# A change to a kernel

A Trainium2 kernel in Tile. Each change is traced through the code before it is run; then its result is given, and at the end why.

## The inputs

From the reference program:

~~~python
kernel_name = 'mk_conv_seq_d1_conv_nchw512_3e84c6'
def setup_inputs(seed: int = 0):
    np.random.seed(seed)
    _w = jnp.asarray
    def _rec_inputs():
        import jax
        import jax.numpy as jnp
        _gk = jax.random.key(seed)
        x = -0.0001732 + 1 * jax.random.normal(jax.random.fold_in(_gk, 1), (4, 512, 48, 48), jnp.float32)
        return x
    x = _rec_inputs()
    def _L0_conv_setup():
        import math
        import jax, jax.numpy as jnp
        import numpy as np
        EPS = 1e-05
        NUM_GROUPS = 32
        def _group_norm(x, scale, bias):
            b, c, h, w = x.shape
            xr = x.reshape(b, NUM_GROUPS, c // NUM_GROUPS, h, w)
            mean = xr.mean(axis=(2, 3, 4), keepdims=True)
            var = xr.var(axis=(2, 3, 4), keepdims=True)
            xn = ((xr - mean) * jax.lax.rsqrt(var + EPS)).reshape(b, c, h, w)
            return xn * scale[None, :, None, None] + bias[None, :, None, None]
        key = jax.random.key(seed)
        ks = jax.random.split(key, 4)
        B, C, H, W = (4, 512, 48, 48)
        return {'x': jax.random.normal(ks[0], (B, C, H, W), dtype=jnp.float32), 'gn_scale': jnp.ones((C,), dtype=jnp.float32), 'gn_bias': jnp.zeros((C,), dtype=jnp.float32), 'qkv_w': jax.random.normal(ks[1], (3 * C, C), dtype=jnp.float32) * (1.0 / math.sqrt(C)), 'qkv_b': jnp.zeros((3 * C,), dtype=jnp.float32), 'proj_w': jax.random.normal(ks[2], (C, C), dtype=jnp.float32) * (1.0 / math.sqrt(C)), 'proj_b': jnp.zeros((C,), dtype=jnp.float32), 'num_heads': 8}
    _L0_conv_all = _L0_conv_setup()
    _L0_conv_in = {k: v for k, v in _L0_conv_all.items() if k in ('gn_scale', 'gn_bias', 'qkv_w', 'qkv_b', 'proj_w', 'proj_b', )}
    del _L0_conv_all
    return {
        "x": x,
        "L0_conv_gn_scale": _L0_conv_in["gn_scale"],
        "L0_conv_gn_bias": _L0_conv_in["gn_bias"],
        "L0_conv_qkv_w": _L0_conv_in["qkv_w"],
        "L0_conv_qkv_b": _L0_conv_in["qkv_b"],
        "L0_conv_proj_w": _L0_conv_in["proj_w"],
        "L0_conv_proj_b": _L0_conv_in["proj_b"],
    }
~~~

## The kernel

This version passes the check below. Parts that the changes do not touch are left out, as marked.

~~~python
import math
from collections import deque
from contextlib import ExitStack
import numpy as np
import concourse.bass as bass
import concourse.tile as tile
from concourse import mybir
from concourse._compat import with_exitstack
from concourse.masks import make_identity
F32 = mybir.dt.float32
F32R = mybir.dt.float32r
F16 = mybir.dt.float16
I32 = mybir.dt.int32
AF = mybir.ActivationFunctionType
ALU = mybir.AluOpType
AX = mybir.AxisListType
PSUM = bass.MemoryType.PSUM
DRAM = bass.MemoryType.DRAM
B, C, T = 4, 512, 48 * 48
HEADS, D = 8, 64
GROUP = C // 32
EPS = 1e-5
P = 128
NC = C // P
NPAIR = HEADS // 2
NG = B * NPAIR
NT = T // P
SCALE = float(np.float16(1.0 / math.sqrt(math.sqrt(D))))
BURST = 3
BEHIND = 2
LAG = 2
GTB = 384
GNB = T // GTB
GTPB = GTB // P
QB = 512
QBLOCKS = [(o, min(QB, T - o)) for o in range(0, T, QB)]
NQ = len(QBLOCKS)
SUM_MIN, SUM_MAX = 256.0, 60000.0
# ... lines 39 to 50 left out
):
    nc = tc.nc
    const = ctx.enter_context(tc.tile_pool(name="const", bufs=1))
    xpool = ctx.enter_context(tc.tile_pool(name="xpool", bufs=2))
    blkp = ctx.enter_context(tc.tile_pool(name="blkp", bufs=2))
    apool = ctx.enter_context(tc.tile_pool(name="apool", bufs=5))
    ppool = ctx.enter_context(tc.tile_pool(name="ppool", bufs=4))
    work = ctx.enter_context(tc.tile_pool(name="work", bufs=2))
    ps_s = ctx.enter_context(tc.tile_pool(name="ps_s", bufs=2, space=PSUM))
    ps_av = ctx.enter_context(tc.tile_pool(name="ps_av", bufs=1, space=PSUM))
    ps_m = ctx.enter_context(tc.tile_pool(name="ps_m", bufs=2, space=PSUM))
    ps_w = ctx.enter_context(tc.tile_pool(name="ps_w", bufs=1, space=PSUM))
    def load_x(b):
        chunks = []
        for c in range(NC):
            t = xpool.tile([P, T], F32, tag=f"x{c}", name=f"x_{b}_{c}")
            for h in range(2):
                cols = bass.ts(h, T // 2)
                nc.sync.dma_start(t[:, cols], x[b, bass.ts(c, P), cols])
            chunks.append(t)
        return chunks
    xs = {0: load_x(0)}
    gsc = const.tile([P, NC], F32, name="gsc")
    gbi = const.tile([P, NC], F32, name="gbi")
    bqkv = const.tile([P, 3 * NC], F32, name="bqkv")
    bproj = const.tile([P, NC], F32, name="bproj")
    wqkv = const.tile([P, NC, 3 * C], F32, name="wqkv")
    wproj = const.tile([P, NC, C], F32, name="wproj")
# ... lines 79 to 83 left out
        cols = bass.ts(part, C)
# ... lines 85 to 88 left out
    ident = const.tile([P, P], F16, name="ident")
    make_identity(nc, ident)
    gmat = const.tile([P, P // GROUP, GROUP], F32, name="gmat")
# ... lines 92 to 103 left out
    mhalf = const.tile([P, NC], F32, name="mhalf")
    nc.gpsimd.memset(mhalf, -0.5)
    bqk = const.tile([P, 2 * NC], F32, name="bqk")
    nc.vector.tensor_scalar(bqk, bqkv[:, : 2 * NC], SCALE, None, ALU.mult)
    kq = []
    for s in range(2):
        ke = const.tile([P, T], F16, name=f"ke{s}")
        ko = const.tile([P, T], F16, name=f"ko{s}")
        qe = const.tile([P, T], F16, name=f"qe{s}")
        qo = const.tile([P, T], F16, name=f"qo{s}")
        vv = const.tile([P, NT, 2, D + 1], F16, name=f"vv{s}")
# ... lines 115 to 120 left out
    sums = []
    for s in range(2):
        t = const.tile([P, GTB], F32, name=f"sums{s}")
# ... lines 124 to 126 left out
    def norm_items(b):
        mv = work.tile([P, NC, 2], F32, tag="mv", name=f"mv_{b}")
        items = []
        def chunk(c):
            st = work.tile([P, GNB, 6], F32, tag="st", name=f"st_{b}_{c}")
            for j in range(GNB):
                nc.vector.bn_stats(st[:, j, :], xs[b][c][:, bass.ts(j, GTB)])
            nc.vector.bn_aggr(mv[:, c, :], st.rearrange("p j s -> p (j s)"))
        def finish():
            pm = ps_w.tile([P, NC], F32, tag="pw", name=f"gmean_{b}")
            nc.tensor.matmul(pm, gmat2, mv[:, :, 0], start=True, stop=True)
            mean = work.tile([P, NC], F32, tag="gmean", name=f"mean_{b}")
            nc.vector.tensor_copy(mean, pm)
            dev = work.tile([P, NC], F32, tag="gdev", name=f"dev_{b}")
            nc.vector.tensor_tensor(dev, mv[:, :, 0], mean, ALU.subtract)
            dev2 = work.tile([P, NC], F32, tag="gdev2", name=f"dev2_{b}")
            nc.vector.tensor_tensor(dev2, dev, dev, ALU.mult)
            var = work.tile([P, NC], F32, tag="gvar", name=f"var_{b}")
            nc.vector.tensor_tensor(var, mv[:, :, 1], dev2, ALU.add)
            pv = ps_w.tile([P, NC], F32, tag="pw", name=f"gvar_{b}")
            nc.tensor.matmul(pv, gmat2, var, start=True, stop=True)
            veps = work.tile([P, NC], F32, tag="veps", name=f"veps_{b}")
            nc.vector.tensor_scalar(veps, pv, EPS, None, ALU.add)
            rstd = work.tile([P, NC], F32, tag="rstd", name=f"rstd_{b}")
            nc.gpsimd.tensor_tensor(rstd, veps, mhalf, ALU.pow)
            ga = work.tile([P, NC], F32, tag="ga", name=f"ga_{b}")
            nc.vector.tensor_tensor(ga, rstd, gsc, ALU.mult)
            mga = work.tile([P, NC], F32, tag="mga", name=f"mga_{b}")
            nc.vector.tensor_tensor(mga, mean, ga, ALU.mult)
            gb = work.tile([P, NC], F32, tag="gb", name=f"gb_{b}")
# ... lines 157 to 162 left out
    def pair_items(g):
        b, pr = divmod(g, NPAIR)
        ke, ko, qe, qo, vv = kq[g % 2]
        hn, pw = {}, {}
        items = []
        def load_hn(key, j):
            t = blkp.tile([P, NC, GTB], F32, tag="blk", name=f"hn_{g}_{key}")
# ... lines 170 to 180 left out
        def mm(part, key, c, name):
            if c == 0:
                pw[name] = ps_w.tile([P, GTB], F32, tag="pw", name=f"{name}_{g}")
            o = part * C + pr * P
            nc.tensor.matmul(
                pw[name],
                wqkv[:, c, o : o + P],
                hn[key][:, c, :],
                start=(c == 0),
                stop=(c == NC - 1),
            )
        def project(part, key, name, done):
            for c in range(NC):
                def one(c=c):
                    mm(part, key, c, name)
                    if c == NC - 1:
                        done(pw[name])
                items.append((0.64, one))
        def put_qk(part, j, even, odd):
            def done(ps):
                col = part * NPAIR + pr
                for lo, t in ((0, even), (D, odd)):
                    nc.scalar.activation(
                        t[lo : lo + D, bass.ts(j, GTB)],
                        ps[lo : lo + D, :],
                        AF.Identity,
                        bias=bqk[lo : lo + D, col : col + 1],
                        scale=SCALE,
                    )
            return done
        def put_v(j):
            def done(ps):
                vt = work.tile([P, GTB], F16, tag="vt", name=f"vt_{g}_{j}")
                col = 2 * NPAIR + pr
                nc.scalar.activation(vt, ps, AF.Identity, bias=bqkv[:, col : col + 1])
                pt = ps_w.tile([P, GTPB, 2, D], F16, tag="pw", name=f"vtr_{g}_{j}")
                for i in range(GTPB):
                    nc.tensor.transpose(
                        pt[:, i, :, :].rearrange("p h d -> p (h d)"),
                        vt[:, bass.ts(i, P)],
                        ident,
                    )
                nc.vector.tensor_copy(vv[:, bass.ts(j, GTPB), :, 0:D], pt)
            return done
        def max_tile(j, i, s, mx):
            t0 = (j * GTPB + i) * P
            for h, (q, k) in enumerate(((qe, ke), (qo, ko))):
                lo = h * D
                pm = ps_m.tile([P, GTB], F32, tag="pm", name=f"pm_{g}_{j}_{i}_{s}_{h}")
                nc.tensor.matmul(
                    pm,
                    q[lo : lo + D, t0 : t0 + P],
                    k[lo : lo + D, bass.ts(s, GTB)],
                    start=True,
                    stop=True,
                )
                nc.vector.tensor_reduce(mx[:, h, i, s : s + 1], pm, AX.X, ALU.max)
        def put_max(j, mx):
            nm = work.tile([P, 2, GTPB], F32, tag="nm", name=f"nm_{g}_{j}")
            nc.vector.tensor_reduce(nm, mx, AX.X, ALU.max, negate=True)
            hl = work.tile([P, 2, GTPB, 2], F16, tag="hl", name=f"hl_{g}_{j}")
            nc.vector.tensor_copy(hl[:, :, :, 0], nm)
            nc.vector.tensor_tensor(hl[:, :, :, 1], nm, hl[:, :, :, 0], ALU.subtract)
            pt = ps_w.tile([P, GTB], F32, tag="pw", name=f"mt_{g}_{j}")
            for h, (lo, q) in enumerate(((D, qe), (0, qo))):
                for i in range(GTPB):
                    nc.tensor.matmul(
                        pt[lo : lo + 2, bass.ts(i, P)],
                        hl[:, h, i, :],
                        ident,
                        start=True,
                        stop=True,
                    )
                nc.scalar.copy(q[lo : lo + 2, bass.ts(j, GTB)], pt[lo : lo + 2, :])
        for j in range(GNB):
            items.append((0.0, lambda j=j: load_hn(("k", j), j)))
            project(1, ("k", j), f"k{j}", put_qk(1, j, ke, ko))
        for j in range(GNB):
# ... lines 259 to 262 left out
            def new_mx(j=j, mx=mx):
                mx[0] = work.tile([P, 2, GTPB, GNB], F32, tag="mx", name=f"mx_{g}_{j}")
# ... lines 265 to 274 left out
    def proj_items(b, j):
        cols = bass.ts(j, GTB)
        at, pw = {}, {}
        def load():
            at[0] = blkp.tile([P, NC, GTB], F32, tag="blk", name=f"a32_{b}_{j}")
            for c in range(NC):
                nc.gpsimd.tensor_copy(at[0][:, c, :], atts[b * NPAIR + c][:, cols])
        def one(o, c):
            if c == 0:
                pw[o] = ps_w.tile([P, GTB], F32, tag="pw", name=f"pr_{b}_{j}_{o}")
            nc.tensor.matmul(
                pw[o],
                wproj[:, c, bass.ts(o, P)],
                at[0][:, c, :],
                start=(c == 0),
                stop=(c == NC - 1),
            )
            if c == NC - 1:
                xt = xs[b][o][:, cols]
                nc.vector.scalar_tensor_tensor(
                    xt, pw[o], bproj[:, o : o + 1], xt, ALU.add, ALU.add
                )
                nc.sync.dma_start(out[b, bass.ts(o, P), cols], xt)
        items = [(0.0, load)]
        for o in range(NC):
            for c in range(NC):
                items.append((0.64, lambda o=o, c=c: one(o, c)))
        return items
    def attend(g, items):
        ke, ko, qe, qo, vv = kq[g % 2]
        heads = ((ke, qe, D + 2), (ko, qo, P))
        att = apool.tile([P, T], F16, tag="att", name=f"att_{g}")
        atts[g] = att
        steps = [(j, h, s) for j in range(GNB) for h in range(2) for s in range(NT // 2)]
        total = sum(w for w, _ in items) or 1.0
        done, nxt = 0.0, 0
        pt, av, avs = {}, {}, {}
        def scores(k):
            j, h, s = steps[k]
            kk, qq, rows = heads[h]
            ps = ps_s.tile([P, 2, 512], F32, tag="ps", name=f"ps_{g}_{k}")
            for i in range(2):
                nc.tensor.matmul(
                    ps[:, i, :GTB],
                    kk[0:rows, bass.ts(2 * s + i, P)],
                    qq[0:rows, bass.ts(j, GTB)],
                    start=True,
                    stop=True,
                )
            pt[k] = ppool.tile([P, 2, GTB], F16, tag="p", name=f"p_{g}_{k}")
            nc.scalar.activation(pt[k], ps[:, :, :GTB], AF.Exp)
        def values(k):
            j, h, s = steps[k]
            if s == 0:
                av[0] = ps_av.tile([D + 1, GTB], F32, tag="av", name=f"av_{g}_{j}_{h}")
            for i in range(2):
                nc.tensor.matmul(
                    av[0],
                    vv[:, 2 * s + i, h, :],
                    pt[k][:, i, :],
                    start=(s == 0 and i == 0),
                    stop=(s == NT // 2 - 1 and i == 1),
                )
            del pt[k]
            if s < NT // 2 - 1:
                return
            if h == 0:
                avs[j] = work.tile([P, GTB], F32, tag="avs", bufs=3, name=f"avs_{g}_{j}")
# ... lines 343 to 348 left out
            inv = work.tile([P, GTB], F32, tag="inv", name=f"inv_{g}_{j}")
            nc.vector.reciprocal(inv[0:97, :], sm[0:97, :])
            for jj in (j - 1, j):
                r = 64 * (jj % 2)
                ib = work.tile([P, GTB], F32, tag="ib", name=f"ib_{g}_{jj}")
                nc.gpsimd.partition_broadcast(ib, inv[r + 32 : r + 33, :], P)
                nc.gpsimd.partition_broadcast(ib[0:D, :], inv[r : r + 1, :], D)
                nc.gpsimd.tensor_tensor(
                    att[:, bass.ts(jj, GTB)], avs[jj], ib, ALU.mult
                )
        n = len(steps)
        for k in range(n + LAG):
            if k < n:
                scores(k)
            share = total * (k + 1) / (n - 4)
            while nxt < len(items) and done <= share:
                w, run = items[nxt]
                run()
                done += w
                nxt += 1
            if k >= LAG:
                values(k - LAG)
        while nxt < len(items):
            items[nxt][1]()
            nxt += 1
    def merged(items, at_block):
        found = []
        for it in items:
            if it[0] == "block":
                found += at_block(it[1])
            else:
                found.append(it)
        return found
    nothing = lambda j: []
    for _, run in norm_items(0) + merged(pair_items(0), nothing):
        run()
    last = B * NPAIR - 1
    for g in range(last + 1):
        b, pr = divmod(g, NPAIR)
        items = []
        if pr == 1 and b + 1 < B:
            xs[b + 1] = load_x(b + 1)
        if pr == 2 and b + 1 < B:
            items += norm_items(b + 1)
        if g < last:
            at_block = nothing
            if pr == 0 and b > 0:
                at_block = lambda j, b=b: proj_items(b - 1, j)
            items += merged(pair_items(g + 1), at_block)
        attend(g, items)
    for j in range(GNB):
        for _, run in proj_items(B - 1, j):
# ... lines 401 to 414 left out
):
    nc = tc.nc
    RES = NC
    const = ctx.enter_context(tc.tile_pool(name="const", bufs=1))
    xpool = ctx.enter_context(tc.tile_pool(name="xpool", bufs=1))
    qkp = ctx.enter_context(tc.tile_pool(name="qkp", bufs=3))
    vpool = ctx.enter_context(tc.tile_pool(name="vpool", bufs=1))
    apool = ctx.enter_context(tc.tile_pool(name="apool", bufs=2 * NPAIR - 1))
    ppool = ctx.enter_context(tc.tile_pool(name="ppool", bufs=3))
    work = ctx.enter_context(tc.tile_pool(name="work", bufs=2))
    small = ctx.enter_context(tc.tile_pool(name="small", bufs=2))
    dram = ctx.enter_context(tc.tile_pool(name="dram", bufs=4, space=DRAM))
    ps_s = ctx.enter_context(tc.tile_pool(name="ps_s", bufs=3, space=PSUM))
    ps_av = ctx.enter_context(tc.tile_pool(name="ps_av", bufs=1, space=PSUM))
    ps_w = ctx.enter_context(tc.tile_pool(name="ps_w", bufs=1, space=PSUM))
    hn = {}
    SPARE = {(1, 2): lambda c: ("res", RES), (1, 3): lambda c: (f"a32_{c}", 1)}
    def load_x(b, j, c, engine):
        o, n = QBLOCKS[j]
        name = f"x_{b}_{c}_{j}"
        if (b, j) in SPARE:
            tag, bufs = SPARE[b, j](c)
            t = work.tile([P, n], F32, tag=tag, bufs=bufs, name=name)
        else:
            t = xpool.tile([P, n], F32, tag=f"x{c}_{j}", name=name)
        engine.dma_start(t, x[b, bass.ts(c, P), o : o + n])
        hn[b, c, j] = t
    def load_block(b, j):
        for c in range(NC):
            load_x(b, j, c, nc.sync)
    gsc = const.tile([P, NC], F32, name="gsc")
    gbi = const.tile([P, NC], F32, name="gbi")
    bqkv = const.tile([P, 3 * NC], F32, name="bqkv")
    bproj = const.tile([P, NC], F32, name="bproj")
    wqkv = const.tile([P, NC, 3 * C], F32, name="wqkv")
# ... lines 450 to 452 left out
    nc.gpsimd.dma_start(bproj, proj_b)
    def load_w(part, cols, engine):
        cols = slice(part * C + cols.start, part * C + cols.stop)
        engine.dma_start(
            wqkv[:, :, cols], qkv_wT[:, cols].rearrange("(c p) o -> p c o", p=P)
        )
    for c in range(NC):
        for j in range(NQ):
            load_x(0, j, c, nc.scalar if c == 0 and j % 2 else nc.sync)
        if c == 0:
            load_w(1, slice(0, P), nc.scalar)
            load_w(0, slice(0, P), nc.scalar)
    load_w(1, slice(P, C), nc.sync)
    load_w(0, slice(P, C), nc.sync)
    load_w(2, slice(0, C), nc.sync)
    bv = const.tile([P, C], F32, name="bv")
    brow = dram.tile([1, C], F32, tag="brow", bufs=1, name="brow")
    nc.sync.dma_start(
        brow.rearrange("a (n p) -> a n p", p=P),
        qkv_b[:, 2 * NC :].rearrange("p n -> n p").unsqueeze(0),
    )
    nc.sync.dma_start(bv, brow.to_broadcast((P, C)))
    whi = const.tile([P, NC, C], F32R, name="whi")
    wlo = const.tile([P, NC, C], F32R, name="wlo")
    wproj = {}
    def load_wproj(c):
        wproj[c] = work.tile([P, C], F32, tag="res", bufs=RES, name=f"wproj_{c}")
        nc.sync.dma_start(wproj[c], proj_wT[bass.ts(c, P), :])
    def split_wproj(c):
        w = wproj.pop(c)
        nc.vector.tensor_copy(whi[:, c, :], w)
        nc.vector.tensor_tensor(
            wlo[:, c, :], w, whi[:, c, :].bitcast(F32), ALU.subtract
        )
    mhalf = const.tile([P, 2], F32, name="mhalf")
    nc.gpsimd.memset(mhalf, -0.5)
    ones = const.tile([P, 1], F32, name="ones")
    nc.gpsimd.memset(ones, 1.0)
    ones16 = const.tile([P, D], F16, name="ones16")
    nc.gpsimd.memset(ones16, 1.0)
    fine = const.tile([P, 2 * QB // P], F32, name="fine")
    nc.gpsimd.memset(fine, 1.0)
    alone = [True]
    def chain_bank(name):
        if alone[0]:
            return ps_s.tile([P, 2, QB], F32, tag="ps", name=name)[:, 0, :]
        return ps_w.tile([P, QB], F32, tag="pw", name=name)
    def small_bank(name):
        return ps_w.tile([P, QB], F32, tag="pw", name=name)
    stat, coef, ab = {}, {}, {}
    ALL = range(NC)
    SQ = 32
    NGROUP = SQ // GROUP
    moments = const.tile([P, 3, SQ], F32, name="moments")
    nc.gpsimd.memset(moments, 1.0)
    def stats(b, j, c):
        if b not in stat:
            stat[b] = small.tile([P, NC, NQ, 6], F32, tag="st", bufs=1, name=f"st_{b}")
        nc.vector.bn_stats(stat[b][:, c, j, :], hn[b, c, j])
    def aggregate(b, chunks=ALL):
        for c in chunks:
            nc.vector.bn_aggr(
                moments[:, 1:, c], stat[b][:, c].rearrange("p j s -> p (j s)")
            )
    def small_tile(n, tag):
        return small.tile([P, n], F32, tag=tag, bufs=1, name=tag)
    def group_scale(b, chunks=ALL):
        turned = small_tile(SQ * 3, "turned")
        nc.vector.transpose(
            turned.rearrange("p (c s) -> p s c", s=3), moments
        )
        grouped = small_tile(NGROUP * 2, "grouped").rearrange("p (g s) -> p g s", s=2)
        for i in range(NGROUP):
            nc.vector.bn_aggr(grouped[:, i, :], turned[:, bass.ts(i, GROUP * 3)])
        veps = small_tile(NGROUP, "veps")
        nc.vector.tensor_scalar(veps, grouped[:, :, 1], EPS, None, ALU.add)
        rstd = small_tile(NGROUP, "rstd")
        nc.gpsimd.tensor_tensor(rstd, veps, mhalf, ALU.pow)
        both = small_tile(SQ * 2, "both").rearrange("p (s c) -> p s c", s=2)
        spread = both.rearrange("p s (g j) -> p s g j", g=NGROUP)
        nc.vector.tensor_copy(
            spread[:, 0], grouped[:, :, 0:1].to_broadcast((P, NGROUP, GROUP))
        )
        coef[b, chunks[0]] = both, spread, rstd
    def coefficients(b, chunks=ALL):
        both, spread, rstd = coef.pop((b, chunks[0]))
        nc.vector.tensor_copy(
            spread[:, 1], rstd.unsqueeze(2).to_broadcast((P, NGROUP, GROUP))
        )
        cols = small_tile(SQ * 2, "cols").rearrange("p (s c) -> p s c", s=2)
        nc.vector.transpose(cols, both)
        cs = slice(chunks[0], chunks[-1] + 1)
        ga, mga, gb = (
            small.tile([P, NC], F32, tag=f"{n}{chunks[0] % 2}", name=f"{n}_{b}")[:, cs]
            for n in ("ga", "mga", "gb")
        )
        nc.vector.tensor_tensor(ga, cols[:, 1, cs], gsc[:, cs], ALU.mult)
        nc.vector.tensor_tensor(mga, cols[:, 0, cs], ga, ALU.mult)
        nc.vector.tensor_tensor(gb, gbi[:, cs], mga, ALU.subtract)
        for i, c in enumerate(chunks):
            ab[b, c] = ga[:, i : i + 1], gb[:, i : i + 1]
    def norm(b, j, c):
        t = hn[b, c, j]
        ga, gb = ab[b, c]
        nc.vector.tensor_scalar(t, t, ga, gb, ALU.mult, ALU.add)
    def norm_chunk(b, c):
        ga, gb = ab[b, c]
        for j in range(NQ):
            t = hn[b, c, j]
            nc.scalar.activation(t, t, AF.Identity, bias=gb, scale=ga)
    def piece(us, run, first=False, last=False, when=None):
        return [us, run, first, last, when, 0, NG]
    def chain_pieces(us, one, steps):
        def run(chunks):
            for c in chunks:
                one(c)
        return [
            piece(us * len(chunks), lambda chunks=chunks: run(chunks), i == 0, last)
            for i, chunks in enumerate(steps)
            for last in (i == len(steps) - 1,)
        ]
    HALVES = (range(NC // 2), range(NC // 2, NC))
    WHOLE = (range(NC),)
    qk = {}
    def qk_steps(g, part, j, bank=None):
        b, pr = divmod(g, NPAIR)
        o, n = QBLOCKS[j]
        pw = {0: bank}
        def one(c):
            if g not in qk:
                qk[g] = [
                    qkp.tile([P, T], F16, tag=a, name=f"{a}_{g}") for a in ("q", "k")
                ]
            if c == 0 and bank is None:
                pw[0] = chain_bank(f"pqk_{g}_{part}_{j}")
            w0 = part * C + pr * P
            for lo in (0, D):
                nc.tensor.matmul(
                    pw[0][lo : lo + D, :n],
                    wqkv[:, c, w0 + lo : w0 + lo + D],
                    hn[b, c, j],
                    start=(c == 0),
                    stop=(c == NC - 1),
                )
            def evacuate():
                col = part * NPAIR + pr
                nc.vector.tensor_scalar(
                    qk[g][part][:, o : o + n],
                    pw[0][:, :n],
                    bqkv[:, col : col + 1],
                    SCALE,
                    ALU.add,
                    ALU.mult,
                )
            if bank is not None:
                return evacuate
            if c == NC - 1:
                evacuate()
        return one
    def qk_chain(g, part, j):
        n = QBLOCKS[j][1]
        steps = qk_steps(g, part, j)
        return chain_pieces(n / 600.0, steps, HALVES if n == QB else WHOLE)
    vv = {}
    def v_chain(b, half, i):
        cols = bass.ts(half, C // 2)
        pw = {}
        def one(a):
            if a == 0:
                if i == 0:
                    vv[b, half] = vpool.tile(
                        [P, NT, C // 2], F16, tag=f"v{half}", name=f"v{half}_{b}"
                    )
                pw[0] = chain_bank(f"pv_{b}_{half}_{i}").rearrange(
                    "p (a n) -> p a n", a=2
                )
            at = (i + a) * P % QB
            for c in range(NC):
                for lo in (0, D):
                    nc.tensor.matmul(
                        pw[0][lo : lo + D, a, :],
                        hn[b, c, i * P // QB][:, at + lo : at + lo + D],
                        wqkv[:, c, 2 * C + half * C // 2 :][:, : C // 2],
                        start=(c == 0),
                        stop=(c == NC - 1),
                    )
            if a == 1:
                nc.vector.tensor_tensor(
                    vv[b, half][:, i : i + 2, :],
                    pw[0],
                    bv[:, cols].unsqueeze(1).to_broadcast((P, 2, C // 2)),
                    ALU.add,
                )
        return chain_pieces(1.72, one, (range(1), range(1, 2)))
    now = [0]
    tasks, loads = deque(), deque()
    normed = {}
    atts, res, at32 = {}, {}, {}
    proj_list = [
        (j, range(m, m + QB // n))
        for j, (_, n) in enumerate(QBLOCKS)
        for m in range(0, NC, QB // n)
    ]
    def rows_of(dram_tensor, b, j, chunks):
        o, n = QBLOCKS[j]
        found = dram_tensor[b, chunks[0] * P : (chunks[-1] + 1) * P, o : o + n]
        return found.rearrange("(m p) n -> p m n", p=P)
    def residual(b, j, chunks):
        n = QBLOCKS[j][1]
        if in_two(b, j):
            tag = f"x{chunks[0]}_{(j - NQ + 2) % 3}"
            xt = xpool.tile([P, QB], F32, tag=tag, name=f"r_{b}_{j}_{chunks[0]}")
        else:
            xt = work.tile(
                [P, QB], F32, tag="res", bufs=RES, name=f"r_{b}_{j}_{chunks[0]}"
            )
        xt = xt.rearrange("p (m n) -> p m n", n=n)
        nc.sync.dma_start(xt, rows_of(x, b, j, chunks))
        res[b, j, chunks[0]] = xt
    def in_two(b, j):
        return b == B - 1 and j >= NQ - 3
    def left_over(b, j):
        return b == B - 1 and j >= NQ - 2
    def att32(b, j, pairs=range(NC)):
        o, n = QBLOCKS[j]
        for c in pairs:
            if left_over(b, j):
                t = xpool.tile([P, n], F32R, tag=f"x{c}_{j}", name=f"a32_{b}_{j}_{c}")
            else:
                t = work.tile(
                    [P, QB], F32R, tag=f"a32_{c}", bufs=1, name=f"a32_{b}_{j}_{c}"
                )
            at32[b, j, c] = t[:, :n]
            nc.scalar.copy(at32[b, j, c], atts[b * NPAIR + c][:, o : o + n])
    def proj_chain(b, j, m, ps, pairs=range(NC)):
        n = QBLOCKS[j][1]
        steps = [(c, w) for c in pairs for w in (whi, wlo)]
        for i, (c, w) in enumerate(steps):
            nc.tensor.matmul(
                ps[:, :n],
                w[:, c, bass.ts(m, P)],
                at32[b, j, c],
                start=(i == 0),
                stop=(i == len(steps) - 1),
            )
    FIRST, LAST = range(NC - 1), range(NC - 1, NC)
    def proj_run(b, j, chunks, pairs=range(NC), bank=None):
        n = QBLOCKS[j][1]
        if bank is None:
            bank = chain_bank(f"pr_{b}_{j}_{chunks[0]}")
        places = [bank[:, i * n : (i + 1) * n] for i in range(len(chunks))]
        for m, ps in zip(chunks, places):
            proj_chain(b, j, m, ps, pairs)
        xt = res[b, j, chunks[0]]
        def evacuate():
            if pairs == LAST:
                ps = bank[:, : len(chunks) * n].rearrange("p (m n) -> p m n", n=n)
                nc.vector.tensor_tensor(xt, ps, xt, ALU.add)
            else:
                for i, m in enumerate(chunks):
                    bias = bproj[:, m : m + 1]
                    nc.vector.scalar_tensor_tensor(
                        xt[:, i], places[i], bias, xt[:, i], ALU.add, ALU.add
                    )
        def store(engine=nc.sync):
            engine.dma_start(rows_of(out, b, j, chunks), xt)
        return evacuate, store
    def proj_piece(b, j, chunks, pairs=range(NC), ahead=None):
        def run():
            evacuate, store = proj_run(b, j, chunks, pairs)
            evacuate()
            if pairs != FIRST:
                loads.append((now[0] + 1, store))
            if ahead is not None:
                loads.append((now[0] + 1, ahead))
        return piece(QB / 290.0 * len(pairs) / NC, run, True, True)
    def proj_pieces(b, j):
        def ahead(k):
            if k < len(proj_list) and not in_two(b, proj_list[k][0]):
                residual(b, *proj_list[k])
        def begin():
            att32(b, j, LAST if in_two(b, j) else range(NC))
            if j == 0:
                ahead(0)
                ahead(1)
        pairs = LAST if in_two(b, j) else range(NC)
        chains = [
            proj_piece(b, j, chunks, pairs, lambda k=k: ahead(k + 2))
            for k, (jj, chunks) in enumerate(proj_list)
            if jj == j
        ]
        return [piece(0.0, begin)], chains
    open_sums = set()
    av, acc, pts, avx, sums, rowd, ibs = {}, {}, {}, {}, {}, {}, {}
    stream = []
    for g in range(NG):
        for j, (o, n) in enumerate(QBLOCKS):
            count = NT * n // QB // BURST
            stream += [(g, j, k, k == count - 1) for k in range(count)]
    per_pair = len(stream) // NG
    per_batch = per_pair * NPAIR
    def scores(u):
        g, j, k, _ = u
        o, n = QBLOCKS[j]
        per = QB // n
        qt, kt = qk[g]
        pt = ppool.tile([P, BURST, 2, QB], F16, tag="p", name=f"p_{g}_{j}_{k}")
        for r in range(BURST):
            ps = ps_s.tile([P, 2, QB], F32, tag="ps", name=f"ps_{g}_{j}_{k}_{r}")
            for a in range(per):
                i = (k * BURST + r) * per + a
                for lo in (0, D):
                    for h in range(2):
                        rows = slice(h * D, (h + 1) * D)
                        nc.tensor.matmul(
                            ps[lo : lo + D, h, a * n : (a + 1) * n],
                            kt[rows, i * P + lo : i * P + lo + D],
                            qt[rows, o : o + n],
                            start=True,
                            stop=True,
                        )
            nc.scalar.activation(pt[:, r], ps, AF.Exp)
        pts[u] = pt
    def values(u):
# ... lines 777 to 779 left out
        per = QB // n
        pt = pts.pop(u)
        if k == 0:
            if j == 0:
                atts[g] = apool.tile([P, T], F16, tag="att", name=f"att_{g}")
            av[0] = ps_av.tile([P, QB], F32, tag="av", name=f"av_{g}_{j}")
        for r in range(BURST):
            for a in range(per):
                i = (k * BURST + r) * per + a
                for h in range(2):
                    lo = h * D
                    nc.tensor.matmul(
                        av[0][lo : lo + D, :n],
                        vv[b, pr // 2][:, i, pr % 2 * P + lo : pr % 2 * P + lo + D],
                        pt[:, r, h, a * n : (a + 1) * n],
                        start=(i == 0),
                        stop=(i == NT - 1),
                    )
        if last and u is not stream[-1]:
            avx[g, j] = work.tile([P, QB], F32, tag="avx", name=f"avx_{g}_{j}")
            nc.vector.tensor_copy(avx[g, j][:, :n], av[0][:, :n])
    def add(u):
        g, j, k, last = u
        pt = pts[u]
        if k == 0:
            acc[g, j] = [pt]
            return
        if j >= NQ - 2 and g == NG - 1 and (last or j == NQ - 1):
            acc[g, j].append(pt)
            return
        before = acc[g, j][0]
        if k == 1:
            acc[g, j] = [
                work.tile(
                    [P, BURST, 2, QB], F16, tag="acc", bufs=1, name=f"acc_{g}_{j}"
                )
            ]
        t = acc[g, j][0]
        nc.vector.tensor_tensor(t, before, pt, ALU.add)
        if last:
            for r in range(1, BURST):
                nc.vector.tensor_tensor(t[:, 0], t[:, 0], t[:, r], ALU.add)
            acc[g, j] = [t[:, :1]]
    def add_up(g, j, bank=None, more=False):
        o, n = QBLOCKS[j]
        per = QB // n
        sl = bank
        if bank is None:
            sl = ps_av.tile([P, QB], F32, tag="av", name=f"sl_{g}_{j}")
# ... lines 829 to 833 left out
        ]
        for i, (t, r, a) in enumerate(steps):
            for h in range(2):
                lo = h * D
                nc.tensor.matmul(
                    sl[lo : lo + D, :n],
                    ones16,
                    t[:, r, h, a * n : (a + 1) * n],
                    start=(i == 0 and (g, j) not in open_sums),
                    stop=(i == len(steps) - 1 and not more),
                )
        if more:
            acc[g, j] = []
            open_sums.add((g, j))
        return sl
    def rows(g, j, sl):
        o, n = QBLOCKS[j]
        sx = work.tile([P, QB], F32, tag="rows", name=f"slx_{g}_{j}")
        nc.vector.tensor_copy(sx[:, :n], sl[:, :n])
        sm = small.tile([P, 2, QB // P], F32, tag="sums", name=f"sums_{g}_{j}")
        for h in range(2):
            nc.sync.dma_start(sm[:, h, : n // P], sx[h * D : h * D + 1, :n])
        sums[g, j] = sm
        return sx
    def divide_here(g, j, source, products, engine):
        o, n = QBLOCKS[j]
        inv = work.tile([P, QB], F32, tag="rows", name=f"inv_{g}_{j}")
        nc.vector.reciprocal(inv[:, :n], source[:, :n])
        engine.tensor_tensor(
            atts[g][:, o : o + n], products[:, :n], inv[:, :n], ALU.mult
        )
    def check_sums(g, j):
        n = QBLOCKS[j][1]
        sm = sums[g, j][:, :, : n // P]
        ok = fine.rearrange("p (h i) -> p h i", h=2)[:, :, : n // P]
        for op, limit in ((ALU.is_ge, SUM_MIN), (ALU.is_le, SUM_MAX)):
            t = small.tile([P, 2, QB // P], F32, tag="in", name=f"in_{g}_{j}")
            t = t[:, :, : n // P]
            nc.gpsimd.tensor_scalar(t, sm, limit, None, op)
            nc.gpsimd.tensor_tensor(ok, ok, t, ALU.mult)
    def invert(g, j):
        n = QBLOCKS[j][1]
        per = n // P
        inv = small.tile([P, 2, QB // P], F32, tag="inv", name=f"inv_{g}_{j}")
        nc.vector.reciprocal(inv[:, :, :per], sums[g, j][:, :, :per])
        row = dram.tile([2, QB], F32, tag="row", name=f"row_{g}_{j}")
        nc.sync.dma_start(
            row[:, :n].rearrange("h (p i) -> p h i", i=per), inv[:, :, :per]
        )
        rowd[g, j] = row
    def spread(g, j):
        n = QBLOCKS[j][1]
        row = rowd.pop((g, j))
        ib = work.tile([P, QB], F32, tag="rows", name=f"ib_{g}_{j}")
        for h in range(2):
            nc.sync.dma_start(
                ib[h * D : (h + 1) * D, :n], row[h : h + 1, :n].to_broadcast((D, n))
            )
        ibs[g, j] = ib
    def divide(g, j):
        o, n = QBLOCKS[j]
        nc.gpsimd.tensor_tensor(
            atts[g][:, o : o + n],
            avx.pop((g, j))[:, :n],
            ibs.pop((g, j))[:, :n],
            ALU.mult,
        )
    beside = []
    def put(pieces, after=0, need=NG):
        for p in pieces:
            p[5], p[6] = after, need
        beside.extend(pieces)
    def put_run(run, *args, when=None, after=0):
        put([piece(0.05, lambda: run(*args), when=when)], after)
    def reload(b, j):
# ... lines 909 to 922 left out
    def normalize(b, j, c):
        norm(b, j, c)
        normed[b, j, c] = now[0]
    def do_tasks(room):
        while tasks and tasks[0][0] <= now[0] and room > 0:
            _, us, run = tasks.popleft()
            run()
            room -= us
    def put_qk(g, part, blocks=range(NQ)):
        for j in blocks:
            put(qk_chain(g, part, j), (g - 2) * per_pair - 1, g)
    def put_v(b, half, tiles=range(0, NT, 2)):
        for i in tiles:
            g = b * NPAIR + 2 * half
            pieces = v_chain(b, half, i)
            last = (b, i * P // QB, NC - 1)
            if half == 0:
                pieces[0][4] = lambda last=last: normed.get(last, now[0]) < now[0]
            put(pieces, (g - 2) * per_pair + 1, g)
    ends = [i for i, u in enumerate(stream) if u[3]]
    projs = {(b, j): proj_pieces(b, j) for b in range(B) for j in range(NQ)}
    def ready(b, j):
        if b < B - 1:
            return BEHIND + 6
        return BEHIND + (4 if j == NQ - 3 else 5)
    def put_convert(b, j):
        end = ends[((b + 1) * NPAIR - 1) * NQ + j]
        put(projs[b, j][0], end + ready(b, j))
    def put_proj(b, j, ahead=None):
        end = ends[((b + 1) * NPAIR - 1) * NQ + j]
        for p in projs[b, j][1]:
            if ahead:
                put_run(*ahead.pop(0))
            put([p], end + ready(b, j) + 1)
    def put_first(b, j):
        for jj, chunks in proj_list:
            if jj == j:
                put([proj_piece(b, j, chunks, FIRST)])
    for b in range(B):
# ... lines 962 to 975 left out
        late = [j for j in range(NQ) if (b + 1, j) in SPARE]
        early = [j for j in range(NQ) if j not in late]
        tiles = {j: range(o // P, (o + n) // P, 2) for j, (o, n) in enumerate(QBLOCKS)}
        for j in early:
            put_v(b, 1, tiles[j])
# ... lines 981 to 1006 left out
        for j in early:
            if j == NQ - 1 and b > 0:
                put_convert(old, 0)
            put_qk(g + 3, 1, (j,))
            put_qk(g + 3, 0, (j,))
            put_run(reload, b + 1, j)
        for j in late:
            put_v(b, 1, tiles[j])
            put_qk(g + 3, 1, (j,))
            put_qk(g + 3, 0, (j,))
        if b > 0:
            for j in range(NQ - 1):
                put_proj(old, j)
                put_convert(old, j + 1)
        put_v(b + 1, 0)
        if b > 0:
            put_proj(old, NQ - 1)
        put_qk(g + 4, 1)
        put_qk(g + 4, 0)
        put_qk(g + 5, 1)
        put_qk(g + 5, 0)
    six = [(1, j) for j in range(NQ)] + [(0, 0)]
    banks = [
        ps_s.tile([P, 2, QB], F32, tag="ps", name=f"ps_{i}") for i in range(3)
    ]
    chains = [qk_steps(0, *a, banks[i // 2][:, i % 2, :]) for i, a in enumerate(six)]
    def all_stats(c):
        for j in range(NQ):
            stats(0, j, c)
        aggregate(0, (c,))
    all_stats(0)
    group_scale(0, (0,))
    for c in range(NC):
        for j in range(NQ):
            if j == 2:
                coefficients(0, (c,))
                norm_chunk(0, c)
            if c + 1 < NC:
                stats(0, j, c + 1)
        if c + 1 < NC:
            aggregate(0, (c + 1,))
            group_scale(0, (c + 1,))
        for i, chain in enumerate(chains):
            evacuate = chain(c)
            if c == NC - 1 and i % 2 == 1:
                before()
                evacuate()
            before = evacuate
    for j in range(1, NQ):
        for p in qk_chain(0, 0, j):
            p[1]()
    for i in range(0, NT, 2):
        for p in v_chain(0, 0, i):
            p[1]()
    alone[0] = False
    credit = [0.0]
    def issue():
        us, run = beside.pop(0)[:2]
        run()
        credit[0] -= us
    def fill(n):
        idle = beside and beside[0][4] and not beside[0][4]()
        if ended(n - 1):
            room = 1.1 if idle else 0.0
        elif ended(n - BEHIND - 1):
            room = 1.1 if idle else 0.5
        else:
            room = 2.4 if idle else 1.1
        do_tasks(room)
        rate, work = 0.0, 0.0
        for us, _, _, _, _, _, need in beside:
            work += us
            left = min(need * per_pair, len(stream) - 4) - n
            rate = max(rate, work / max(left, 1))
        credit[0] = min(credit[0] + rate, 4.0)
        closed = False
        while beside:
            us, _, first, last, when, after, _ = beside[0]
            if after > n or (first and closed) or (when and not when()):
                break
            if us > 0.1 and credit[0] < us / 2:
                break
            issue()
            closed = closed or last
    def wanted(g):
        while any(p[6] <= g for p in beside):
            while loads:
                loads.popleft()[1]()
            while tasks:
                tasks.popleft()[2]()
            issue()
            credit[0] = max(credit[0], 0.0)
    ended = lambda n: 0 <= n < len(stream) and stream[n][3]
    end = len(stream)
    soon = ends[-3:-1]
    def block_at(n):
        return stream[n][:2] if ended(n) and n not in soon else None
    for n in range(end):
        now[0] = n
        while loads and loads[0][0] <= n:
            loads.popleft()[1]()
        summed = block_at(n - BEHIND - 1)
        if summed:
            rows(*summed, add_up(*summed))
        wanted(stream[n][0])
        scores(stream[n])
        if n > 0:
            add(stream[n - 1])
        if summed:
            fill(n)
# ... lines 1117 to 1123 left out
        if block_at(n - BEHIND - 4):
            divide(*block_at(n - BEHIND - 4))
        if not summed:
            fill(n)
        if n - BEHIND in soon:
            g, j = stream[n - BEHIND][:2]
            sx = rows(g, j, add_up(g, j))
            if n - BEHIND == soon[1]:
                divide_here(g, j, sx, avx[g, j], nc.gpsimd)
# ... lines 1133 to 1145 left out
    sl = ps_s.tile([P, 2, QB], F32, tag="ps", name="sl_last")[:, 0, :]
    add_up(g, j, sl, more=True)
    add(stream[-1])
    values(stream[-1])
    add_up(g, j, sl)
    every = fine.shape[1] + n
    fines = work.tile([P, QB], F32, tag="rows", name="fines")[:, :every]
    ok = work.tile([P, QB], F32, tag="avx", name="ok")[:, :n]
    nc.scalar.copy(fines[:, :n], sl[:, :n])
    nc.gpsimd.tensor_scalar(ok, fines[:, :n], SUM_MIN, None, ALU.is_ge)
    nc.gpsimd.tensor_scalar(fines[:, :n], fines[:, :n], SUM_MAX, None, ALU.is_le)
    nc.gpsimd.tensor_tensor(fines[:, :n], fines[:, :n], ok, ALU.mult)
    nc.gpsimd.tensor_copy(fines[:, n:], fine)
# ... lines 1159 to 1167 left out
    for i, (jj, chunks) in enumerate(rest):
        if i % 2 == 0:
            banks = ps_s.tile([P, 2, QB], F32, tag="ps", name=f"rest_{i}")
        ends_of.append(proj_run(b, jj, chunks, LAST, banks[:, i % 2, :]))
    good = small.tile([P, 1], F32, tag="good", bufs=1, name="good")
    pf = small_bank("count")[:1, :1]
    for i, (evacuate, store) in enumerate(ends_of):
        if i == NC - 1:
            nc.vector.tensor_reduce(good, fines, AX.X, ALU.add)
            nc.tensor.matmul(pf, good, ones, start=True, stop=True)
        if i == len(rest) - 1:
            nc.vector.tensor_scalar(flag, pf, P * every - 0.5, None, ALU.is_lt)
        evacuate()
        store(nc.scalar if i % 2 else nc.sync)
@with_exitstack
def group_norm_attention(ctx: ExitStack, tc: tile.TileContext, *args):
    nc = tc.nc
    keep = ctx.enter_context(tc.tile_pool(name="keep", bufs=1))
    flag = keep.tile([1, 1], I32, name="flag")
# ... lines 1187 to 1190 left out
    fails = nc.values_load(
        flag[0:1, 0:1],
        min_val=0,
        max_val=1,
        skip_runtime_bounds_check_because="it is the result of a comparison",
    )
    with tc.If(fails > 0):
# ... lines 1198 to 1206 left out
):
    import concourse.bacc as bacc
    from concourse.bass_utils import run_bass_kernel_spmd
    def columns(v):
        return np.ascontiguousarray(np.asarray(v).reshape(-1, P).T)
# ... lines 1212 to 1219 left out
    }
    nc = bacc.Bacc("TRN2", target_bir_lowering=False, num_devices=1)
    args = [
        nc.dram_tensor(n, a.shape, mybir.dt.from_np(a.dtype), kind="ExternalInput").ap()
        for n, a in arrays.items()
    ]
    out = nc.dram_tensor("out_dram", (B, C, T), F32, kind="ExternalOutput").ap()
# ... lines 1227 to 1231 left out
~~~

## The check

Each version is built for the chip and then run in the instruction-level simulator with its race detector on. The run must end, and the outputs must be finite and agree with the reference within bounds. A version can fail by a data race, a semaphore race, a deadlock, NaN or inf, wrong values, a read of memory that it has not written, or a refusal by the build. The simulator fills memory that was never written with NaN and refuses most reads of bytes that still belong to an earlier tile. Tile gives a tile its slot at its first write; tiles of one tag take their slots in the order in which the code first writes them, while other ready work may be reordered; a deadlock over slots is found when the kernel is built.

## Change 1, to the kernel above

~~~diff
--- before.py
+++ after.py
@@ -578,7 +578,7 @@
         b, pr = divmod(g, NPAIR)
         o, n = QBLOCKS[j]
         pw = {0: bank}
-        def one(c):
+        def one(c, row=None, more=False, less=False):
             if g not in qk:
                 qk[g] = [
                     qkp.tile([P, T], F16, tag=a, name=f"{a}_{g}") for a in ("q", "k")
@@ -586,13 +586,14 @@
             if c == 0 and bank is None:
                 pw[0] = chain_bank(f"pqk_{g}_{part}_{j}")
             w0 = part * C + pr * P
+            rows = slice(0, P) if row is None else slice(row, row + D)
             for lo in (0, D):
                 nc.tensor.matmul(
                     pw[0][lo : lo + D, :n],
-                    wqkv[:, c, w0 + lo : w0 + lo + D],
-                    hn[b, c, j],
-                    start=(c == 0),
-                    stop=(c == NC - 1),
+                    wqkv[rows, c, w0 + lo : w0 + lo + D],
+                    hn[b, c, j][rows],
+                    start=(c == 0 and not more),
+                    stop=(c == NC - 1 and not less),
                 )
             def evacuate():
                 col = part * NPAIR + pr
@@ -1046,12 +1047,19 @@
         if c + 1 < NC:
             aggregate(0, (c + 1,))
             group_scale(0, (c + 1,))
-        for i, chain in enumerate(chains):
-            evacuate = chain(c)
-            if c == NC - 1 and i % 2 == 1:
-                before()
-                evacuate()
-            before = evacuate
+        for i in range(0, len(chains), 2):
+            pair = chains[i : i + 2]
+            if i + 2 < len(chains):
+                for turn in (0, 1):
+                    done = [
+                        chain(c, (turn + k) % 2 * D, turn == 1, turn == 0)
+                        for k, chain in enumerate(pair)
+                    ]
+            else:
+                done = [chain(c) for chain in pair]
+            if c == NC - 1:
+                for evacuate in done:
+                    evacuate()
     for j in range(1, NQ):
         for p in qk_chain(0, 0, j):
             p[1]()
~~~

### Trace

1. The diff, hunk by hunk.
- Hunk 1: `one(c)` in `qk_steps` gains `row`, `more`, `less` with defaults. No buffer is touched.
- Hunk 2: the matmul operands become `wqkv[rows, c, ...]` and `hn[b, c, j][rows]`, with `rows` either all 128 partitions or 64 from `row`. `start` is dropped when `more`, `stop` when `less`. The output stays `pw[0][lo : lo + D, :n]`.
- Hunk 3: the prologue loop runs chains in pairs. Pairs i=0 and i=2 issue each chunk as two K=64 halves; pair i=4 issues whole chunks. Evacuations follow each pair at c=3. It touches `banks[0..2]` (tag `ps`, pool `ps_s`, bufs=3) and `qk[0]`.

2. Do the other callers change? `chain_pieces` calls `one(c)`, so `row=None`, `rows = slice(0, P)`, and both flags reduce to the old expressions. `hn[b, c, j][rows]` is then the full tile. The main-loop chains emit what they emitted before.

3. Bank layout. Each `banks[i]` is `[P, 2, QB]` fp32: 2 × 512 × 4 = 4096 bytes per partition, two banks. `banks[i // 2][:, i % 2, :]` gives each chain its own 2 KiB bank. `six` = (1,0), (1,1), (1,2), (1,3), (1,4), (0,0). T = 2304 gives QBLOCKS of 512, 512, 512, 512, 256. Name the six banks A0, A1, B0, B1, C0, C1. Pair i=0 uses A0 and A1, pair i=2 uses B0 and B1, and pair i=4 (4+2 < 6 is false) takes the `else` branch with C0 (n=256) and C1.

4. Operand legality. With `row=64`, `wqkv[64:128, c, ...]` and `hn[...][64:128]` both start at partition 64, K=64, M=64, N=512. The output starts at partition 0 or 64. Tile positions are (0,0), (0,64), (64,0), (64,64), all multiples of 32. `scores` already forms `kt[rows, ...]` and `qt[rows, ...]` on the same geometry, there in fp16. Here the operands are fp32; the Trainium skill does not say that fp32 excludes row tiles. The bytes read were written by `load_w` and `norm_chunk(0, c)` as before, over all 128 partitions.

5. TensorE order for c=0, pair i=0, with `row = (turn + k) % 2 * D`:
- turn 0, k=0: bank A0, rows 0:64, lo=0 then lo=64, `start=True` (M1, M2).
- turn 0, k=1: bank A1, rows 64:128, lo=0 then lo=64, `start=True` (M3, M4).
- turn 1, k=0: bank A0, rows 64:128, lo=0 then lo=64, `start=False` (M5, M6).
- turn 1, k=1: bank A1, rows 0:64, lo=0 then lo=64, `start=False` (M7, M8).
Pair i=2 repeats this on B0 and B1. Pair i=4 then issues four K=128 matmuls.

6. Are the sums right if the writes land one after another? Per bank and lo, M1 sets `start` on partitions 0–63 and M2 on 64–127, which are different quadrants, so M2 clears none of M1's bits. M3 and M4 clear only bank A1. M5 to M8 find their bits set and add. At c=1 and c=2 neither flag is set in either turn. At c=3, turn 0 has `less=True` and no stop; turn 1 has `less=False` and stops. Each chain covers rows 0:64 and 64:128 once per chunk, so all 512 input channels are summed once. The arithmetic holds.

7. Can two row tiles write one bank at the same time? Bank A0, partitions 0–63, is written by M1 (row tile 0) and by M5 (row tile 64). Partitions 64–127 are written by M2 (row tile 0) and M6 (row tile 64). Bank A1 has M3 with M7 and M4 with M8. Each such pair hits the same bank, quadrants and columns from different row tiles. The Trainium skill, page "PSUM — Partial Sum Buffer", states that different row tiles may not access one bank at the same time, that software must synchronise them, and that two such writes into one bank × quadrant raise the collision error.

8. What orders M1 before M5? Both are on the TensorE queue. Tile gives two TensorE instructions queue order only, with no semaphore between them, and that is not enough across row tiles. No wait is added by the diff. The Trainium skill, page "TensorE: Matmul & The Clock Gate", states that matmuls start and end in program order, yet matmuls on different tiles run concurrently with starts a few nanoseconds apart. M1 to M4 occupy tiles (0,0), (0,64), (64,0), (64,64), four disjoint tiles that can stream together.

9. Does the alternation close it? M5 uses tile (64,0), the tile of M3, and M3 ends no earlier than M1 and M2 by end order. If M5 could not begin until M3 had fully left its tile, M1 would be finished. The same page, however, describes the drain of one matmul overlapping the fill of the next, so reuse of a tile is not a completion fence. M7 on tile (0,0) follows M3 into A1; the earlier user of (0,0) is M1, which is issued before M3, so that chain does not even cover M3. M7 comes after M5 and M6 in start order only, and those write A0 from the other row tile. No printed line makes M7 wait for M3 or M4 to complete. In `scores`, by contrast, row tile h always writes `ps[.., h, ..]`, its own bank, so no bank there sees two row tiles. The changed prologue puts both row tiles into one bank and quadrant, four matmuls apart, with nothing but queue order. The suspicion stands, first at c=0 on A0.

10. Middle and last trips. At c=1, pair i=0 starts on A0 with row tile 0; the previous A0 write was M6 of c=0 on row tile 64, separated by twelve... counted: M7, M8, eight B matmuls and four C matmuls, fourteen in all, the last four using all 128 rows. Inside each chunk the pattern of step 5 recurs, so the unordered pairs appear for c=0 to 3 on A0, A1, B0 and B1.

11. Evacuations. `done` holds the closures of the last turn; `evacuate` reads `pw[0][:, :n]` and writes `qk[0][part][:, o : o + n]`. At c=3 the old code evacuated after chains 1, 3 and 5, both members each time; the new code does so after each pair. Six evacuations cover k blocks 0–4 and q block 0. Each follows its chain's final matmuls in program order, and the VectorE read is a cross-engine dependency that Tile guards. `before` is no longer bound; whether the left-out lines of the main loop use that name is not visible.

12. Slots and space. No tile is added. The three `ps` tiles are first written in the order 0, 1, 2 with bufs=3, as before, so no slot cycle arises.

13. Weighing. Values are right under sequential execution, operands are legal on the printed rules, and no allocation changes. The one fault is step 7 to 9: accumulating writes from two row tiles into one PSUM bank × quadrant without a semaphore, present on every schedule because TensorE order is fixed. A builder that refuses the pattern, or a detector that accepts the intervening matmuls as ordering, would alter the outcome; neither shows in the printed lines. The forecast is a PSUM bank conflict reported as a data race in the prologue, at M5 against M1 on `banks[0][:, 0, :]`.

Verdict before the run: it fails with a data race (chance of passing: 36 in 100).

### Result

The version failed with a data race.

~~~text
PsumBankConflict: PSUM bank conflict (core 0): PE WRITE(ps_0_166) and the earlier PE WRITE(ps_0_166) both use PSUM bank 0, partitions 0-31, and nothing orders them: the earlier instruction is PE instruction #1 and engine PE is only synchronized with PE instructions through #0. PSUM collision: two Tensor Engine matmuls from different row tiles (stationary operands at SBUF partitions 0 and 64, tiling mode 64x64) write the same PSUM bank quadrant (partitions 0-63 and 0-63) without ordering. The PE array runs different row tiles of one tiling mode concurrently; on trn2 this is NRT error 1004 (PSUM_COLLISION) at 4 or more fp32 columns per matmul and silently wrong sums at 1-2 columns.
Prior Instruction I-220 :  PE Matmult wait:S[Activation_49]>=1 out=[dt.float32@ps_0_166_set:[[1024, 64], [1, 512]]] in=[dt.float32@x_0_0_0_105_set:[[512, 64], [1, 512]], dt.float32@wqkv_100_set+512:[[6144, 64], [1, 64]]] start_tensor_calc=True stop_tensor_calc=False tile_size=(64, 64) tile_position=(0, 0) 
Current Instruction I-224 :  PE Matmult out=[dt.float32@ps_0_166_set:[[1024, 64], [1, 512]]] in=[dt.float32@x_0_0_0_105_set+32768:[[512, 64], [1, 512]], dt.float32@wqkv_100_set+393728:[[6144, 64], [1, 64]]] start_tensor_calc=False stop_tensor_calc=False tile_size=(64, 64) tile_position=(64, 0) 
~~~

## Trying a fix

Steps 7 to 9 found it. The message's I-220 is M1, row tile 0, and I-224 is M5, row tile 64, both in `banks[0][:, 0, :]`. Here each change of row tile in a bank and quadrant needs a completed wait or an explicit drain between the turns; a synchronised read supplies such a wait.

~~~diff
--- before.py
+++ after.py
@@ -1053,7 +1053,12 @@
                 for turn in (0, 1):
                     done = [
-                        chain(c, (turn + k) % 2 * D, turn == 1, turn == 0)
+                        chain(c, (turn + k + c) % 2 * D, turn == 1, turn == 0)
                         for k, chain in enumerate(pair)
                     ]
+                    if turn == 0:
+                        seen = small.tile(
+                            [P, 2, QB // P], F32, tag="sums", name=f"seen_{c}_{i}"
+                        )
+                        nc.scalar.copy(seen[:, :, :1], banks[i // 2][:, :, :1])
             else:
                 done = [chain(c) for chain in pair]
~~~

The copy reads column 0 of both banks on all partitions, so it waits for turn 0's four matmuls, and turn 1 waits for the copy. Adding `c` to the row choice keeps each bank's row tile across the chunk boundary, leaving eight guarded switches. The `sums` slots are reused, so no space is added. The main risk is a simulator that refuses a read inside an open accumulation group; otherwise the sums are unchanged. Chance of passing: 80 in 100.

The patched version stopped with an error in the simulator.

~~~text
RuntimeError: Attempt to read from psum tensor ps_0_166 but that data is in the middle of an accumulation group. 
~~~

### A second try, on top of the first

The first try's cause stands, but its patch fell short. Its `nc.scalar.copy` read `banks[i // 2][:, :, :1]` after turn 0, while `stop` was still false, and the simulator refuses `ps_0_166` as "in the middle of an accumulation group". The guard therefore cannot be a read of the open bank. The repair must keep the two row tiles out of one bank instead. PSUM has 8 banks: the three `ps` tiles take 6, and `ps_av` and `ps_w` hold one each, idle in this prologue. Six chains plus two second banks make exactly 8, so the first pair can keep its row split with one bank per row tile, added at evacuation. Splitting the second pair also would need 10, so that pair alone returns to whole chunks. Each split bank then runs its own group from c=0 to c=3.

~~~diff
--- before.py
+++ after.py
@@ -575,9 +575,9 @@
     WHOLE = (range(NC),)
     qk = {}
-    def qk_steps(g, part, j, bank=None):
+    def qk_steps(g, part, j, bank=None, second=None):
         b, pr = divmod(g, NPAIR)
         o, n = QBLOCKS[j]
-        pw = {0: bank}
-        def one(c, row=None, more=False, less=False):
+        pw = {0: bank, D: second}
+        def one(c, row=None):
             if g not in qk:
                 qk[g] = [
@@ -590,15 +590,24 @@
             for lo in (0, D):
                 nc.tensor.matmul(
-                    pw[0][lo : lo + D, :n],
+                    pw[row or 0][lo : lo + D, :n],
                     wqkv[rows, c, w0 + lo : w0 + lo + D],
                     hn[b, c, j][rows],
-                    start=(c == 0 and not more),
-                    stop=(c == NC - 1 and not less),
+                    start=(c == 0),
+                    stop=(c == NC - 1),
                 )
             def evacuate():
                 col = part * NPAIR + pr
+                source = pw[0]
+                if second is not None:
+                    source = work.tile(
+                        [P, QB], F32, tag="rows", name=f"both_{g}_{part}_{j}"
+                    )
+                    nc.scalar.copy(source[:, :n], second[:, :n])
+                    nc.vector.tensor_tensor(
+                        source[:, :n], pw[0][:, :n], source[:, :n], ALU.add
+                    )
                 nc.vector.tensor_scalar(
                     qk[g][part][:, o : o + n],
-                    pw[0][:, :n],
+                    source[:, :n],
                     bqkv[:, col : col + 1],
                     SCALE,
@@ -1031,5 +1040,12 @@
         ps_s.tile([P, 2, QB], F32, tag="ps", name=f"ps_{i}") for i in range(3)
     ]
-    chains = [qk_steps(0, *a, banks[i // 2][:, i % 2, :]) for i, a in enumerate(six)]
+    seconds = {
+        0: ps_av.tile([P, QB], F32, tag="av", name="second_0"),
+        1: small_bank("second_1"),
+    }
+    chains = [
+        qk_steps(0, *a, banks[i // 2][:, i % 2, :], seconds.get(i))
+        for i, a in enumerate(six)
+    ]
     def all_stats(c):
         for j in range(NQ):
@@ -1050,15 +1066,10 @@
         for i in range(0, len(chains), 2):
             pair = chains[i : i + 2]
-            if i + 2 < len(chains):
+            if i == 0:
                 for turn in (0, 1):
                     done = [
-                        chain(c, (turn + k + c) % 2 * D, turn == 1, turn == 0)
+                        chain(c, (turn + k) % 2 * D)
                         for k, chain in enumerate(pair)
                     ]
-                    if turn == 0:
-                        seen = small.tile(
-                            [P, 2, QB // P], F32, tag="sums", name=f"seen_{c}_{i}"
-                        )
-                        nc.scalar.copy(seen[:, :, :1], banks[i // 2][:, :, :1])
             else:
                 done = [chain(c) for chain in pair]
~~~

Each bank of the first pair now sees one row tile for all four chunks, and no group is read before its stop. The two halves sum to the same 512 channels. PSUM use stays at 8 banks, and the `rows` slots already exist, so no space is added. The `av` and `pw` slots are freed by the evacuations before the main loop needs them. What remains is an unseen objection to the row-tiled fp32 matmuls or in left-out lines. Chance of passing: 88 in 100.

The patched version passed the check.

The run confirms that one bank per row tile clears the check; the patched version was not run on a chip. It cures the fault but gives up the row split of pair i=2. "must keep the two row tiles out of one bank" says too much: a completion wait would also order them. "The guard therefore cannot be a read of the open bank" holds for these matmuls as written, in this simulator; the hardware allows a synchronised read in the middle of a group. "eight guarded switches" counts copies; each guarded two banks, so sixteen.

## Why change 1 failed

The Trainium skill, page "PSUM — Partial Sum Buffer", gives the rule: different row tiles must not write one bank × quadrant at once, and software must synchronise them. In the original kernel all 128 rows formed one row tile, and the two `lo` writes hit different quadrants.

A chip is likely harmed: the page gives error 1004 from four columns, and these have 512. Actual overlap with three matmuls between was not run.

The trace in hindsight. The forecast was right, and steps 7 and 8 decided it. The result settles step 13's doubts: the build accepted the pattern, including the fp32 row tiles left open in step 4, and the detector did not count the intervening matmuls as ordering. Step 9's claim that tile reuse is no completion fence is an inference, not run on a chip. Its "in start order only" is false by the page that step 8 cites: matmuls also end in program order, but neither order keeps two writes from overlapping. Step 11 left `before` open on left-out lines; the patched version leaves it unbound there too and passed. The refused read in the first try came from that try's own copy, not from a second fault in the change.

To carry over. When a change splits a matmul's contraction into partition halves, list for each PSUM bank and quadrant which row tiles write it. Alternating banks between turns orders nothing under the checker; two row tiles of one tiling mode that would write one bank and quadrant need separate banks or quadrants, or a wait or an explicit drain between them for the earlier write's completion.
